# A change to a kernel

A Trainium2 kernel in raw Bass. Each change is traced through the code before it is run; then its result is given, and at the end why.

## The inputs

The reference program's inputs, by name, type and shape:

~~~text
x: float32 [4, 512, 128]
ctx_1024: float32 [4, 32, 128]
L0_xattn_Wq: float32 [128, 128]
L0_xattn_Wk: float32 [128, 128]
L0_xattn_Wv: float32 [128, 128]
L0_xattn_gru_wih: float32 [384, 128]
L0_xattn_gru_whh: float32 [384, 128]
L0_xattn_gru_bih: float32 [384]
L0_xattn_gru_bhh: float32 [384]
L0_xattn_slot_norm_w: float32 [128]
L0_xattn_input_norm_w: float32 [128]
L0_ffn_Wg: float32 [128, 8]
L0_ffn_W1: float32 [8, 128, 512]
L0_ffn_W2: float32 [8, 512, 128]
~~~

## The kernel

This version passes the check below. Parts that the changes do not touch are left out, as marked.

~~~python
import concourse.bass as bass
from concourse import mybir
from contextlib import ExitStack
def slot_attention_and_switch_ffn(
    nc: bass.Bass,
    x: bass.AP,
    ctx_in: bass.AP,
    Wq: bass.AP,
    Wk: bass.AP,
    Wv: bass.AP,
    wih: bass.AP,
    whh: bass.AP,
# ... lines 13 to 20 left out
):
# ... lines 22 to 27 left out
    P = 128
    B, N, D = x.shape
    M = ctx_in.shape[1]
    G3 = wih.shape[0]
    E = Wg.shape[1]
    H = W1.shape[2]
    CAP = N // E
    NG = 2
    BG = B // NG
    C = N // P
    CG = BG * C
# ... lines 39 to 46 stand in the diff
    EPS_LN = 1e-5
    SCALE = float(D) ** -0.5
    DROPPED = 1024.0
    ctx = ExitStack()
    with ctx:
        def sb(name, shape, dt=f32):
            return ctx.enter_context(nc.sbuf_tensor(name, shape, dt))
        def sem(name):
            return ctx.enter_context(nc.semaphore(name))
        def sems(name, n):
            return [sem(f"{name}{i}") for i in range(n)]
        x_tok = sb("x_tok", [P, B * C, D])
        xn_tok = sb("xn_tok", [P, B * C, D])
# ... lines 60 to 73 stand in the diff
        Wg_t = sb("Wg_t", [P, E])
        Wg_c = sb("Wg_c", [P, E])
        WkvT = sb("WkvT", [P, 2, D])
# ... lines 77 to 92 stand in the diff
        pair_iota = sb("pair_iota", [P, NP])
        rev = sb("rev", [P, CG, E])
        mhalf = sb("mhalf", [P, B * C])
        stats = sb("stats", [P, B * C, 6])
        mv = sb("mv", [P, B * C, 2])
# ... lines 98 to 122 stand in the diff
        lsum = sb("lsum", [P, B * C])
        gate = sb("gate", [P, B * C])
        first = sb("first", [P, B * C, E])
        fmax = sb("fmax", [P, B * C])
# ... lines 127 to 130 left out
        slot0 = sb("slot0", [P, B * C])
        slot = sb("slot", [P, B * C])
        slot_r = sb("slot_r", [P, B * C], f32r)
# ... lines 134 to 140 stand in the diff
        xln = x_tok
        srow = h2
        hid = [a[:, :, :].rearrange("p b n -> p (b n)").rearrange("p (e j s) -> p e j s", e=2, j=J)
               for a in (r_b, z_b)]
        xe = q_b[:, :, :].rearrange("p b n -> p (b n)").rearrange("p (e b c) -> p e b c", e=E, b=B)
        oT = d_b
        res = h
        bank = [ctx.enter_context(nc.psum_tensor(f"bank{i}", [P, N], f32)) for i in range(8)]
        RB, ZB, HB, XB = ([bank[4 * g + k] for g in range(NG)] for k in range(4))
        tok_bank = [bank[0], bank[1], bank[4], bank[5]]
        row_bank = [bank[2], bank[3], bank[6], bank[7]]
        logit_bank = [bank[2], bank[7]]
        pos_bank = [bank[3], bank[6]]
        hid_bank = [bank[2], bank[3]]
        y_bank = [bank[6], bank[7]]
        back_bank = [bank[2], bank[3], bank[6], bank[7]]
        x_in = sems("x_in", B)
        ctx_in_s, wkv_in, wq_in, wih_in, whh_in = (sem(n) for n in ("ctx_ld", "wkv_ld", "wq_ld", "wih_ld", "whh_ld"))
# ... lines 159 to 172 stand in the diff
        lgP, lgs, lmx, dl, lx, ls, gt, fi, fm, mk, posP, mp, pr, so, sl, slr = (
            sem(n) for n in ("lgP", "lgs", "lmx", "dl", "lx", "ls", "gt", "fi", "fm", "mk", "posP", "mp",
                             "pr", "so", "sl", "slr"))
        dsp, xeP, xeC, srP, srC, cmb, hidP, hidC, yP, yh, yl, accP, oTs, backP, fin = (
            sem(n) for n in ("dsp", "xeP", "xeC", "srP", "srC", "cmb", "hidP", "hidC", "yP", "yh", "yl",
                             "accP", "oTs", "backP", "fin"))
        block = ctx.enter_context(nc.Block())
        def batch(g, i):
            return BG * g + i
        @block.sync
        def _(sp):
# ... lines 184 to 188 left out
            for b in range(B):
                sp.wait_ge(fin, (b + 1) * C)
                sp.dma_start(out[b].rearrange("(c p) d -> p c d", p=P),
                             res[:, b, :].rearrange("p (c d) -> p c d", d=D)).then_inc(out_done[b], 16)
# ... lines 193 to 195 left out
        def _(pool):
            nc.gpsimd.memset(ident[:, :], 0.0).then_inc(pool_set, 1)
            nc.gpsimd.memset(tri[:, :], 1.0).then_inc(pool_set, 1)
            pool.wait_ge(pool_set, 2)
            nc.gpsimd.affine_select(out=ident[:, :], in_=ident[:, :], compare_op=ALU.not_equal, fill=1.0,
                                    base=0, pattern=[[-1, P]], channel_multiplier=1).then_inc(pool_set, 1)
            nc.gpsimd.affine_select(out=tri[:, :], in_=tri[:, :], compare_op=ALU.is_gt, fill=0.0,
                                    base=0, pattern=[[1, P]], channel_multiplier=-1).then_inc(pool_set, 1)
            nc.gpsimd.iota(slot_iota[:, :], [[1, N]], base=0, channel_multiplier=0,
                           allow_small_or_imprecise_dtypes=True).then_inc(pool_set, 1)
            nc.gpsimd.iota(pair_iota[:, :], [[P, NP]], base=0, channel_multiplier=1,
# ... lines 207 to 215 stand in the diff
            pool.wait_ge(crho, 1)
            nc.gpsimd.tensor_tensor(rho_c[:, :], rho_c[:, :], mhalf[:, 0:1], ALU.pow).then_inc(crho, 1)
            for b in range(B):
                cs = slice(b * C, (b + 1) * C)
                pool.wait_ge(xmv, (b + 1) * C)
                nc.gpsimd.tensor_scalar(rstd[:, cs], mv[:, cs, 1], 1.0, EPS_LN, ALU.mult, ALU.add).then_inc(xrstd, 1)
                pool.wait_ge(xrstd, 2 * b + 1)
                nc.gpsimd.tensor_tensor(rstd[:, cs], rstd[:, cs], mhalf[:, 0:C], ALU.pow).then_inc(xrstd, 1)
            def rho_step(g, t):
                s = S[g]
                pool.wait_ge(s["msT"], t + 1)
# ... lines 227 to 247 stand in the diff
                pool.wait_ge(x2mv, (b + 1) * C)
                nc.gpsimd.tensor_scalar(rstd[:, cs], mv[:, cs, 1], 1.0, EPS_LN, ALU.mult, ALU.add).then_inc(x2rs, 1)
                pool.wait_ge(x2rs, 2 * b + 1)
                nc.gpsimd.tensor_tensor(rstd[:, cs], rstd[:, cs], mhalf[:, 0:C], ALU.pow).then_inc(x2rs, 1)
                pool.wait_ge(xhi, b + 1)
                nc.gpsimd.tensor_tensor(x_lo[:, cs, :], xln[:, cs, :], x_hi[:, cs, :].bitcast(f32),
                                        ALU.subtract).then_inc(xlo, 1)
        @block.scalar
        def _(act):
            act.dma_start(ctx_t[:, :], ctx_in.rearrange("b m d -> (b m) d")).then_inc(ctx_in_s, 16)
            act.dma_start(rows[0:3, :], bih.rearrange("(a d) -> a d", d=D)).then_inc(rows_in, 16)
            act.dma_start(rows[3:6, :], bhh.rearrange("(a d) -> a d", d=D)).then_inc(rows_in, 16)
            act.dma_start(rows[6:7, :], slot_w.rearrange("(a d) -> a d", d=D)).then_inc(rows_in, 16)
            act.dma_start(rows[7:8, :], input_w.rearrange("(a d) -> a d", d=D)).then_inc(rows_in, 16)
            act.dma_start(Wk_t[:, :], Wk).then_inc(wkv_in, 16)
            act.dma_start(Wv_t[:, :], Wv).then_inc(wkv_in, 16)
            act.dma_start(Wq_t[:, :], Wq).then_inc(wq_in, 16)
            act.dma_start(whh_t[:, :, :], whh.rearrange("(a p) d -> p a d", p=P)).then_inc(whh_in, 16)
            act.dma_start(wih_t[:, :, :], wih.rearrange("(a p) d -> p a d", p=P)).then_inc(wih_in, 16)
            act.dma_start(Wg_t[:, :], Wg).then_inc(wg_in, 16)
            act.wait_ge(wtr, 2)
            nc.scalar.activation(WkvT[:, :, :], bank[0][:, 0:2 * P].rearrange("p (a d) -> p a d", d=D),
                                 ACT.Copy).then_inc(wtr_c, 1)
            act.wait_ge(wtr, 3)
            nc.scalar.activation(whhT[:, :], bank[2][:, 0:G3], ACT.Copy).then_inc(wtr_c, 1)
            act.wait_ge(wtr, 4)
            nc.scalar.activation(wihT[:, :], bank[1][:, 0:G3], ACT.Copy).then_inc(wtr_c, 1)
            def square(g, i, t):
                s, b = S[g], batch(g, i)
                act.wait_ge(s["h_ready"], BG * t + i + 1)
                nc.scalar.activation(h2[:, b, :], h[:, b, :], ACT.Square).then_inc(s["sq"], 1)
            for b in range(B):
                act.wait_ge(xnT, b + 1)
                nc.scalar.activation(h[:, b, :], bank[4 + b][:, :], ACT.Copy).then_inc(S[b // BG]["h_ready"], 1)
                square(b // BG, b % BG, 0)
            for b in range(B):
                act.wait_ge(xTp, b + 1)
                nc.scalar.activation(xT[:, b, :], bank[4 + b][:, :], ACT.Copy).then_inc(xTc, 1)
            def exps(g, t):
                s = S[g]
# ... lines 288 to 298 stand in the diff
                nc.scalar.activation(z_b[:, b, :], ZB[g][:, :], ACT.Tanh, bias=half_b[:, 1:2],
                                     scale=0.5).then_inc(s["tz"], 1)
            def candidate(g, i, t):
                s, b, k = S[g], batch(g, i), BG * t + i + 1
                act.wait_ge(s["q2"], k)
                nc.scalar.activation(n_b[:, b, :], q_b[:, b, :], ACT.Tanh, bias=cols[:, 2:3]).then_inc(s["n"], 1)
# ... lines 305 to 333 stand in the diff
                    cs = slice(b * C, (b + 1) * C)
                    act.wait_ge(x2P, b + 1)
                    nc.scalar.activation(x2_tok[:, cs, :], tok_bank[b][:, :].rearrange("p (c d) -> p c d", d=D),
                                         ACT.Copy).then_inc(x2c, 1)
                    act.wait_ge(x2ln, (b + 1) * C)
                    nc.scalar.activation(x_hi[:, cs, :], xln[:, cs, :], ACT.Copy).then_inc(xhi, 1)
# ... lines 340 to 342 left out
            for b in range(B):
                act.wait_ge(xeP, b + 1)
                nc.scalar.activation(xe[:, :, b, :], tok_bank[b][:, :].rearrange("p (e c) -> p e c", c=CAP),
                                     ACT.Copy).then_inc(xeC, 1)
                act.wait_ge(srP, b + 1)
                nc.scalar.activation(srow[:, b, :], row_bank[b][:, :], ACT.Copy).then_inc(srC, 1)
            def gelu(k):
                for e in range(2):
                    for half in range(2):
                        n = (2 * k + e) * 2 + half
                        act.wait_ge(hidP, n + 1)
                        dst = hid[k % 2][:, e, 2 * half:2 * half + 2, :]
                        if k >= 2:
                            act.wait_ge(yP, k - 1)
                        nc.scalar.activation(dst, hid_bank[half][:, :].rearrange("p (a s) -> p a s", s=B * CAP),
                                             ACT.Gelu_apprx_tanh).then_inc(hidC, 1)
            def y_high(k):
# ... lines 360 to 362 left out
                nc.scalar.activation(y_hi[:, k % 2, :, :], y_bank[k % 2][:, :].rearrange("p (b d) -> p b d", d=D),
                                     ACT.Copy).then_inc(yh, 1)
# ... lines 365 to 369 left out
            for b in range(B):
                act.wait_ge(accP, NP - 1 + b + 1)
                nc.scalar.activation(oT[:, b, :], tok_bank[b][:, :], ACT.Copy).then_inc(oTs, 1)
        @block.vector
        def _(dve):
            v = nc.vector
            v.memset(mean_w[:, :], 1.0 / D).then_inc(dve_set, 1)
# ... lines 377 to 389 stand in the diff
            def x_stats(b):
                dve.wait_ge(x_in[b], 16)
                for c in range(b * C, (b + 1) * C):
# ... lines 393 to 396 left out
            def x_norm(b):
                dve.wait_ge(xrstd, 2 * b + 2)
                for c in range(b * C, (b + 1) * C):
                    v.tensor_scalar(xn_tok[:, c, :], x_tok[:, c, :], mv[:, c, 0:1], rstd[:, c:c + 1],
                                    ALU.subtract, ALU.mult).then_inc(xnorm, 1)
            x_stats(0)
            dve.wait_ge(crho, 2)
            v.tensor_scalar(ctx_n[:, :], ctx_t[:, :], rho_c[:, 0:1], None, ALU.mult).then_inc(cnorm, 1)
# ... lines 405 to 407 left out
            v.tensor_copy(cols[:, :], bank[3][:, 0:8]).then_inc(m_c, 1)
            dve.wait_ge(m_c, 1)
            v.tensor_tensor(half_b[:, :], cols[:, 0:2], cols[:, 3:5], ALU.add).then_inc(m_c, 1)
            dve.wait_ge(wtr, 2)
            v.tensor_scalar(PnT[:, :], bank[3][:, 0:P], cols[:, 7:8], None, ALU.mult).then_inc(m_c, 1)
            dve.wait_ge(m_c, 3)
# ... lines 414 to 453 stand in the diff
                dve.wait_ge(s["denc"], t + 1)
# ... lines 455 to 464 stand in the diff
                v.scalar_tensor_tensor(out=q_b[:, b, :], in0=HB[g][:, :], scalar=cols[:, 5:6], in1=r_b[:, b, :],
                                       op0=ALU.add, op1=ALU.mult).then_inc(s["q"], 1)
                dve.wait_ge(s["q"], k)
                dve.wait_ge(s["xn"], k)
                v.tensor_tensor(q_b[:, b, :], q_b[:, b, :], XB[g][:, :], ALU.add).then_inc(s["q2"], 1)
# ... lines 470 to 510 stand in the diff
                dve.wait_ge(x2c, b + 1)
                for c in range(b * C, (b + 1) * C):
                    v.bn_stats(stats[:, c, :], x2_tok[:, c, :]).then_inc(x2st, 1)
# ... lines 514 to 516 left out
            def x2_norm(b):
                dve.wait_ge(x2rs, 2 * b + 2)
                for c in range(b * C, (b + 1) * C):
                    v.tensor_scalar(xln[:, c, :], x2_tok[:, c, :], mv[:, c, 0:1], rstd[:, c:c + 1],
                                    ALU.subtract, ALU.mult).then_inc(x2ln, 1)
            def route(g):
                gs = slice(g * CG, (g + 1) * CG)
                full = [P, CG, E]
                def wide(a):
                    return a[:, gs].unsqueeze(2).broadcast_to(full)
                dve.wait_ge(lgP, g + 1)
                dve.wait_ge(x2rs, 2 * BG * (g + 1))
                v.tensor_tensor(lg[:, gs, :], logit_bank[g][:, 0:CG * E].rearrange("p (c e) -> p c e", e=E),
                                wide(rstd), ALU.mult).then_inc(lgs, 1)
# ... lines 531 to 555 left out
                v.scalar_tensor_tensor(out=slot[:, gs], in0=slot0[:, gs], scalar=float(CAP * E), in1=over[:, gs],
                                       op0=ALU.add, op1=ALU.add).then_inc(sl, 1)
# ... lines 558 to 565 left out
            for g in range(NG):
                x2_stats(batch(g, 0))
                x2_norm(batch(g, 0))
                x2_stats(batch(g, 1))
                x2_norm(batch(g, 1))
                route(g)
                dispatch_hot(batch(g, 0))
                dispatch_hot(batch(g, 1))
            def combine_hot(k):
                if k >= 2:
# ... lines 576 to 582 stand in the diff
                if k >= 2:
                    dve.wait_ge(accP, k - 1)
                v.tensor_tensor(y_lo[:, k % 2, :, :], y_bank[k % 2][:, :].rearrange("p (b d) -> p b d", d=D),
                                y_hi[:, k % 2, :, :].bitcast(f32), ALU.subtract).then_inc(yl, 1)
# ... lines 587 to 589 left out
            for b in range(B):
                dve.wait_ge(backP, b + 1)
                for c in range(C):
                    n = b * C + c
                    v.scalar_tensor_tensor(out=res[:, b, c * D:(c + 1) * D], in0=back_bank[b][:, c * D:(c + 1) * D],
                                           scalar=gate[:, n:n + 1], in1=x2_tok[:, n, :],
                                           op0=ALU.mult, op1=ALU.add).then_inc(fin, 1)
        @block.tensor
        def _(pe):
            mm = nc.tensor.matmul
            tr = nc.tensor.transpose
            pe.wait_ge(pool_set, 4)
            pe.wait_ge(rows_in, 64)
            tr(bank[3][:, 0:8], rows[:, :], ident[0:8, 0:8]).then_inc(wtr, 1)
# ... lines 604 to 608 left out
            tr(bank[3][:, 0:P], ctx_n[:, :], ident[:, :]).then_inc(wtr, 1)
            pe.wait_ge(whh_in, 16)
            for a in range(3):
                last = tr(bank[2][:, a * P:(a + 1) * P], whh_t[:, a, :], ident[:, :])
            last.then_inc(wtr, 1)
            pe.wait_ge(wih_in, 16)
            for a in range(3):
                last = tr(bank[1][:, a * P:(a + 1) * P], wih_t[:, a, :], ident[:, :])
            last.then_inc(wtr, 1)
            def norm_T(b):
                pe.wait_ge(xnorm, (b + 1) * C)
                for c in range(C):
                    last = tr(bank[4 + b][:, c * P:(c + 1) * P], xn_tok[:, b * C + c, :], ident[:, :])
                last.then_inc(xnT, 1)
# ... lines 623 to 625 left out
            mm(bank[0][:, 0:B * M], WkvT[:, 0, :], PnT[:, :], start=True, stop=True)
            mm(bank[0][:, B * M:2 * B * M], WkvT[:, 1, :], PnT[:, :], start=True, stop=True).then_inc(kv_p, 1)
            norm_T(1)
# ... lines 629 to 665 stand in the diff
                if i > 0:
# ... lines 667 to 681 stand in the diff
                    last = tr(bank[4 + b][:, c * P:(c + 1) * P], x_tok[:, b * C + c, :], ident[:, :])
                last.then_inc(xTp, 1)
            def x2_back(b):
                g = b // BG
                pe.wait_ge(x2T, b + 1)
                for c in range(C):
                    last = tr(tok_bank[b][:, c * P:(c + 1) * P], xT[:, b, c * P:(c + 1) * P], ident[:, :])
                last.then_inc(x2P, 1)
                for c in range(C):
                    n = (b % BG) * C + c
                    last = mm(logit_bank[g][:, n * E:(n + 1) * E], xT[:, b, c * P:(c + 1) * P], Wg_c[:, :],
                              start=True, stop=True)
# ... lines 694 to 724 stand in the diff
                pe.wait_ge(mk, g + 1)
                m4 = mask[:, g * CG:(g + 1) * CG, :].rearrange("p (b c) e -> p b c e", c=C)
                o4 = pos_bank[g][:, 0:CG * E].rearrange("p (b c e) -> p b c e", c=C, e=E)
                for i in range(BG):
                    for k in range(1, C):
                        mm(o4[:, i, k:C, :].rearrange("p c e -> p (c e)"), ones_b[:, :],
                           m4[:, i, 0:C - k, :].rearrange("p c e -> p (c e)"), start=(i == 0 and k == 1),
                           stop=False, skip_group_check=True)
                last = mm(pos_bank[g][:, 0:CG * E], tri[:, :],
                          mask[:, g * CG:(g + 1) * CG, :].rearrange("p c e -> p (c e)"),
                          start=False, stop=True, skip_group_check=True)
                last.then_inc(posP, 1)
            def slot_rows(b):
                pe.wait_ge(slr, b // BG + 1)
                for c in range(C):
                    last = mm(row_bank[b][:, c * P:(c + 1) * P], slot_r[:, b * C + c:b * C + c + 1].broadcast_to([P, P]),
                              ident_r[:, :], start=True, stop=True)
                last.then_inc(srP, 1)
            def dispatch(b):
                pe.wait_ge(xlo, b + 1)
                pe.wait_ge(x2ln, (b + 1) * C)
                for c in range(C):
                    pe.wait_ge(dsp, b * C + c + 1)
                    for part in (x_hi, x_lo):
                        last = mm(tok_bank[b][:, :], part[:, b * C + c, :], disp[:, b % 2, c, :],
# ... lines 750 to 757 left out
            def up(k):
                for e in range(2):
                    ex_ = 2 * k + e
                    rhs = xe[:, ex_, :, :].rearrange("p b c -> p (b c)")
                    for half in range(2):
# ... lines 763 to 765 left out
                        for a in range(2):
                            j = 2 * half + a
                            last = mm(hid_bank[half][:, a * B * CAP:(a + 1) * B * CAP],
                                      W1_t[:, ex_, j * P:(j + 1) * P], rhs, start=True, stop=True)
                        last.then_inc(hidP, 1)
            def down(k):
# ... lines 772 to 774 left out
                for b in range(B):
                    for j in range(J):
                        for e in range(2):
                            last = mm(y_bank[k % 2][e * CAP:(e + 1) * CAP, b * D:(b + 1) * D],
                                      hid[k % 2][:, e, j, b * CAP:(b + 1) * CAP], W2_t[:, 2 * k + e, j, :],
                                      start=(j == 0), stop=(j == J - 1))
                last.then_inc(yP, 1)
            def combine(k):
                pe.wait_ge(yl, k + 1)
# ... lines 784 to 790 stand in the diff
            pe.wait_ge(w1_in, 16)
            pe.wait_ge(w2_in, 16)
            pe.wait_ge(xeC, B)
# ... lines 794 to 802 left out
            for b in range(B):
                pe.wait_ge(oTs, b + 1)
                for c in range(C):
                    last = tr(back_bank[b][:, c * P:(c + 1) * P], oT[:, b, c * P:(c + 1) * P], ident[:, :])
                last.then_inc(backP, 1)
# ... lines 808 to 826 left out
~~~

## The check

Each version is built for the chip and then run in the instruction-level simulator with its race detector on. The run must end, and the outputs must be finite and agree with the reference within bounds. A version can fail by a data race, a semaphore race, a deadlock, NaN or inf, wrong values, a read of memory that it has not written, or a refusal by the build. The simulator fills memory that was never written with NaN and refuses most reads of bytes that still belong to an earlier tile. The race detector takes semaphore waits and drains, with what follows from them, as order. Queue order serves between TensorE's matmuls and transposes, except in the row-tile case below; on another engine it does not order a compute instruction's write after an earlier compute instruction's read, whatever the distance. It also counts as data races, when nothing orders them, two engines on one PSUM bank and 32-partition quadrant, reads included; two matmuls from different row tiles of one tiling mode into one bank and quadrant; and two Pool instructions in which different Q7 cores both read or both write the same 16 partitions, the cores being counted from each operand's start partition. A wait on an engine's compute instruction covers its earlier compute instructions. Most reads of SBUF or PSUM bytes last written under another tensor's name are refused, padding included.

## Change 1, to the kernel above

~~~diff
--- before.py
+++ after.py
@@ -39,8 +39,10 @@
     J = H // P
     NP = E // 2
     KG = BG * M
+    NH = N // 2
+    HS = [(hf, i) for hf in range(2) for i in range(BG)]
     SQ = 32
-    NB = N // SQ
+    NB = NH // SQ
     ITERS = 3
     EPS_RMS = 1e-6
     EPS_ATT = 1e-6
@@ -60,14 +62,7 @@
         xT = sb("xT", [P, B, N])
         h = sb("h", [P, B, N])
         h2 = sb("h2", [P, B, N])
-        ctx_t = sb("ctx_t", [P, D])
-        ctx_n = sb("ctx_n", [P, D])
-        ctx_sq = sb("ctx_sq", [P, D])
         Wq_t = sb("Wq_t", [P, D])
-        Wk_t = sb("Wk_t", [P, D])
-        Wv_t = sb("Wv_t", [P, D])
-        wih_t = sb("wih_t", [P, 3, D])
-        whh_t = sb("whh_t", [P, 3, D])
         rows = sb("rows", [8, D])
         cols = sb("cols", [P, 8])
         half_b = sb("half_b", [P, 2])
@@ -77,16 +72,18 @@
         wihT = sb("wihT", [P, G3])
         whhT = sb("whhT", [P, G3])
         PnT = sb("PnT", [P, B * M])
-        kvT = sb("kvT", [P, 2, B * M])
+        kT = sb("kT", [P, B * M])
         Msc = sb("Msc", [P, B * M])
-        VW = [sb(f"VW{g}", [KG, G3]) for g in range(NG)]
+        VW = [sb(f"VW{b}", [P, G3], f32r) for b in range(B)]
         W1_t = sb("W1_t", [P, E, H])
         W2_t = sb("W2_t", [P, E, J, D])
         ident = sb("ident", [P, P])
         ident_r = sb("ident_r", [P, P], f32r)
         center = sb("center", [P, P])
         mean_w = sb("mean_w", [P, M])
-        block1 = sb("block1", [KG, KG])
+        block1 = sb("block1", [P, P])
+        fold = sb("fold", [P, P])
+        pick = sb("pick", [P, 2, 4, 4, M], f32r)
         tri = sb("tri", [P, P], bf16)
         ones_b = sb("ones_b", [P, P], bf16)
         slot_iota = sb("slot_iota", [P, N])
@@ -98,25 +95,34 @@
         rstd = sb("rstd", [P, B * C])
         ssq = sb("ssq", [P, 1])
         rho_c = sb("rho_c", [P, 1])
-        mse = [sb(f"mse{g}", [KG, NB]) for g in range(NG)]
-        rho = [sb(f"rho{g}", [KG, NB]) for g in range(NG)]
-        rhoT = [sb(f"rhoT{g}", [KG, N]) for g in range(NG)]
-        sc = [sb(f"sc{g}", [KG, N]) for g in range(NG)]
-        smax = [sb(f"smax{g}", [KG, 1]) for g in range(NG)]
-        nmax = [sb(f"nmax{g}", [KG, 1]) for g in range(NG)]
-        esum = [sb(f"esum{g}", [KG, 1]) for g in range(NG)]
-        einv = [sb(f"einv{g}", [KG, 1]) for g in range(NG)]
+        mse = [sb(f"mse{g}", [P, NB]) for g in range(NG)]
+        rho = [sb(f"rho{g}", [P, NB]) for g in range(NG)]
+        rhoT = [sb(f"rhoT{g}", [P, NH]) for g in range(NG)]
+        sc = [sb(f"sc{g}", [P, NH]) for g in range(NG)]
+        smax = [sb(f"smax{g}", [P, 1]) for g in range(NG)]
+        nmax = [sb(f"nmax{g}", [P, 1]) for g in range(NG)]
+        omax = [sb(f"omax{g}", [KG, 1]) for g in range(NG)]
+        esum = [sb(f"esum{g}", [P, 1]) for g in range(NG)]
+        einv = [sb(f"einv{g}", [P, 1]) for g in range(NG)]
         ex = sc
-        dlhs = [sb(f"dlhs{g}", [KG, KG]) for g in range(NG)]
-        denc = [sb(f"denc{g}", [KG, NB]) for g in range(NG)]
-        deni = [sb(f"deni{g}", [KG, NB]) for g in range(NG)]
-        attn = [sb(f"attn{g}", [KG, N]) for g in range(NG)]
+        dlhs = [sb(f"dlhs{g}", [P, P]) for g in range(NG)]
+        denc = [sb(f"denc{g}", [P, NB]) for g in range(NG)]
+        deni = [sb(f"deni{g}", [P, NB]) for g in range(NG)]
+        attn = [sb(f"attn{g}", [P, NH]) for g in range(NG)]
+        at_hi = [sb(f"at_hi{g}", [P, NH], f32r) for g in range(NG)]
+        at_lo = [sb(f"at_lo{g}", [P, NH], f32r) for g in range(NG)]
         msT = attn
+        at4 = sb("at4", [P, B, N], f32r)
         r_b = sb("r_b", [P, B, N])
         z_b = sb("z_b", [P, B, N])
         q_b = sb("q_b", [P, B, N])
         n_b = sb("n_b", [P, B, N])
         d_b = sb("d_b", [P, B, N])
+        wih_t = n_b[:, 0, 0:G3].rearrange("p (a d) -> p a d", d=D)
+        whh_t = n_b[:, 1, 0:G3].rearrange("p (a d) -> p a d", d=D)
+        Wk_t, Wv_t = n_b[:, 2, 0:D], n_b[:, 2, D:2 * D]
+        ctx_t, ctx_n, ctx_sq = (n_b[:, 3, k * D:(k + 1) * D] for k in range(3))
+        v4 = q_b[:, :, 0:P]
         lg = sb("lg", [P, B * C, E])
         lmax = sb("lmax", [P, B * C])
         lex = sb("lex", [P, B * C, E])
@@ -134,7 +140,7 @@
         x_hi = sb("x_hi", [P, B * C, D], f32r)
         x_lo = sb("x_lo", [P, B * C, D], f32r)
         disp = sb("disp", [P, 2, C, N], f32r)
-        comb = sb("comb", [P, 2, B, N], f32r)
+        comb = [at4, sb("comb", [P, B, N], f32r)]
         y_hi = sb("y_hi", [P, 2, B, D], f32r)
         y_lo = sb("y_lo", [P, 2, B, D], f32r)
         x2_tok = xn_tok
@@ -159,14 +165,14 @@
         rows_in, wg_in = sem("rows_ld"), sem("wg_ld")
         w1_in, w2_in = sem("w1_ld"), sem("w2_ld")
         out_done = sems("out_done", B)
-        pool_set, dve_set = sem("pool_set"), sem("dve_set")
+        pool_set, dve_set, fold_set, pick_set = (sem(n) for n in ("pool_set", "dve_set", "fold_set", "pick_set"))
         xstat, xmv, xrstd, xnorm, xnT, hinit, xTp, xTc = (
             sem(n) for n in ("xstat", "xmv", "xrstd", "xnorm", "xnT", "hinit", "xTp", "xTc"))
         cssq, crho, cnorm, wtr, wtr_c, kv_p, kv_c, m_p, m_c, vw_p, vw_c = (
             sem(n) for n in ("cssq", "crho", "cnorm", "wtr", "wtr_c", "kv_p", "kv_c", "m_p", "m_c", "vw_p", "vw_c"))
         names = ["h_ready", "sq", "ms", "msT", "mse", "rho", "rhoT", "smax", "nmax", "exp", "einv",
-                 "dlhs", "den", "denT", "denc", "deni", "rdT", "attn",
-                 "rh", "xn", "zp", "tr", "r", "q", "q2", "tz", "n", "d", "e"]
+                 "dlhs", "den", "denT", "denc", "deni", "rdT", "attn", "omax", "fmx", "fold", "ahi", "alo",
+                 "st", "at4", "rh", "xn", "zp", "tr", "r", "q", "q2", "tz", "z", "zh", "n", "c"]
         S = [{k: sem(f"{k}_{'AB'[g]}") for k in names} for g in range(NG)]
         x2T, x2P, x2st, x2mv, x2rs, x2ln, x2c, xhi, xlo = (
             sem(n) for n in ("x2T", "x2P", "x2st", "x2mv", "x2rs", "x2ln", "x2c", "xhi", "xlo"))
@@ -207,9 +213,12 @@
                            allow_small_or_imprecise_dtypes=True).then_inc(pool_set, 1)
             nc.gpsimd.iota(rev[:, :, :], [[0, CG], [-1, E]], base=E, channel_multiplier=0,
                            allow_small_or_imprecise_dtypes=True).then_inc(pool_set, 1)
-            def rsqrt(dst, src, eps, wait_sem, wait_val, mid, done, done_val, mh):
-                pool.wait_ge(wait_sem, wait_val)
-                nc.gpsimd.tensor_scalar(dst, src, eps, None, ALU.add).then_inc(mid, 1)
+            for k in range(2):
+                nc.gpsimd.tensor_copy(fold[:, k * KG:(k + 1) * KG], ident[:, 0:KG]).then_inc(fold_set, 1)
+            pool.wait_ge(fold_set, 2)
+            for k in range(2):
+                nc.gpsimd.tensor_tensor(fold[:, k * KG:(k + 1) * KG], fold[:, k * KG:(k + 1) * KG],
+                                        ident[:, KG:P], ALU.add).then_inc(fold_set, 1)
             pool.wait_ge(dve_set, 5)
             pool.wait_ge(cssq, 1)
             nc.gpsimd.tensor_scalar(rho_c[:, :], ssq[:, :], 1.0 / D, EPS_RMS, ALU.mult, ALU.add).then_inc(crho, 1)
@@ -227,21 +236,21 @@
                 nc.gpsimd.tensor_scalar(mse[g][:, :], msT[g][:, :].rearrange("p (j q) -> p j q", q=SQ)[:, :, 0],
                                         1.0, EPS_RMS, ALU.mult, ALU.add).then_inc(s["mse"], 1)
                 pool.wait_ge(s["mse"], t + 1)
-                nc.gpsimd.tensor_tensor(rho[g][:, :], mse[g][:, :], mhalf[0:KG, 0:NB], ALU.pow).then_inc(s["rho"], 1)
+                nc.gpsimd.tensor_tensor(rho[g][:, :], mse[g][:, :], mhalf[:, 0:NB], ALU.pow).then_inc(s["rho"], 1)
             def gru_step(g, i, t):
                 s, b, k = S[g], batch(g, i), BG * t + i + 1
-                pool.wait_ge(s["tr"], k)
-                nc.gpsimd.tensor_scalar(r_b[:, b, :], r_b[:, b, :], 0.5, 0.5, ALU.mult, ALU.add).then_inc(s["r"], 1)
-                pool.wait_ge(s["n"], k)
-                nc.gpsimd.tensor_tensor(d_b[:, b, :], h[:, b, :], n_b[:, b, :], ALU.subtract).then_inc(s["d"], 1)
+                pool.wait_ge(s["tz"], k)
+                nc.gpsimd.tensor_scalar(d_b[:, b, :], z_b[:, b, :], 0.5, 0.5, ALU.mult, ALU.add).then_inc(s["z"], 1)
+                pool.wait_ge(s["z"], k)
+                nc.gpsimd.tensor_tensor(d_b[:, b, :], d_b[:, b, :], h[:, b, :], ALU.mult).then_inc(s["zh"], 1)
             rho_step(0, 0)
             for t in range(ITERS):
+                rho_step(1, t)
                 gru_step(0, 0, t)
-                rho_step(1, t)
                 gru_step(0, 1, t)
-                gru_step(1, 0, t)
                 if t + 1 < ITERS:
                     rho_step(0, t + 1)
+                gru_step(1, 0, t)
                 gru_step(1, 1, t)
             for b in range(B):
                 cs = slice(b * C, (b + 1) * C)
@@ -288,11 +297,17 @@
                 act.wait_ge(s["nmax"], t + 1)
                 nc.scalar.activation(ex[g][:, :], sc[g][:, :], ACT.Exp, bias=nmax[g][:, 0:1],
                                      accum_out=esum[g][:, 0:1]).then_inc(s["exp"], 1)
+            def spread(g, i, t):
+                s, k = S[g], BG * t + i + 1
+                act.wait_ge(s["st"], k)
+                nc.scalar.activation(at4[:, batch(g, i), :], XB[g][:, :], ACT.Copy).then_inc(s["at4"], 1)
             def reset(g, i, t):
                 s, b, k = S[g], batch(g, i), BG * t + i + 1
                 act.wait_ge(s["rh"], k)
                 nc.scalar.activation(r_b[:, b, :], RB[g][:, :], ACT.Tanh, bias=half_b[:, 0:1],
                                      scale=0.5).then_inc(s["tr"], 1)
+                act.wait_ge(s["tr"], k)
+                nc.scalar.activation(r_b[:, b, :], r_b[:, b, :], ACT.Copy, bias=0.5, scale=0.5).then_inc(s["r"], 1)
             def update(g, i, t):
                 s, b, k = S[g], batch(g, i), BG * t + i + 1
                 act.wait_ge(s["zp"], k)
@@ -305,29 +320,23 @@
             act.wait_ge(m_c, 4)
             exps(0, 0)
             for t in range(ITERS):
-                reset(0, 0, t)
-                update(0, 0, t)
-                candidate(0, 0, t)
-                if t + 1 < ITERS:
-                    square(0, 0, t + 1)
-                reset(0, 1, t)
-                exps(1, t)
-                update(0, 1, t)
-                candidate(0, 1, t)
-                if t + 1 < ITERS:
-                    square(0, 1, t + 1)
-                reset(1, 0, t)
-                update(1, 0, t)
-                candidate(1, 0, t)
-                if t + 1 < ITERS:
-                    square(1, 0, t + 1)
-                reset(1, 1, t)
-                if t + 1 < ITERS:
-                    exps(0, t + 1)
-                update(1, 1, t)
-                candidate(1, 1, t)
-                if t + 1 < ITERS:
-                    square(1, 1, t + 1)
+                for g in range(NG):
+                    spread(g, 0, t)
+                    spread(g, 1, t)
+                    reset(g, 0, t)
+                    update(g, 0, t)
+                    candidate(g, 0, t)
+                    if g == 0:
+                        exps(1, t)
+                    elif t + 1 < ITERS:
+                        exps(0, t + 1)
+                    if t + 1 < ITERS:
+                        square(g, 0, t + 1)
+                    reset(g, 1, t)
+                    update(g, 1, t)
+                    candidate(g, 1, t)
+                    if t + 1 < ITERS:
+                        square(g, 1, t + 1)
             for g in range(NG):
                 for i in range(BG):
                     b = batch(g, i)
@@ -377,13 +386,19 @@
             v.memset(ones_b[:, :], 1.0).then_inc(dve_set, 1)
             v.memset(block1[:, :], 0.0).then_inc(dve_set, 1)
             dve.wait_ge(dve_set, 3)
-            for i in range(BG):
+            for i in range(P // M):
                 last = v.memset(block1[i * M:(i + 1) * M, i * M:(i + 1) * M], 1.0)
             last.then_inc(dve_set, 1)
             v.memset(mhalf[:, :], -0.5).then_inc(dve_set, 1)
             dve.wait_ge(pool_set, 4)
             v.tensor_scalar(center[:, :], ident[:, :], -1.0 / D, None, ALU.add).then_inc(dve_set, 1)
             v.tensor_copy(ident_r[:, :], ident[:, :]).then_inc(dve_set, 1)
+            v.memset(pick[:, :, :, :, :].bitcast(f32), 0.0).then_inc(pick_set, 1)
+            dve.wait_ge(pick_set, 1)
+            for part in range(2):
+                for rep in range(2):
+                    v.tensor_copy(pick[:, part, :, 2 * rep + part, :],
+                                  ident[:, :].rearrange("p (a m) -> p a m", m=M)).then_inc(pick_set, 1)
             dve.wait_ge(ctx_in_s, 16)
             v.tensor_tensor_reduce(out=ctx_sq[:, :], in0=ctx_t[:, :], in1=ctx_t[:, :], scale=1.0, scalar=0.0,
                                    op0=ALU.mult, op1=ALU.add, accum_out=ssq[:, 0:1]).then_inc(cssq, 1)
@@ -414,40 +429,53 @@
             v.tensor_scalar(half_b[:, :], half_b[:, :], 0.5, None, ALU.mult).then_inc(m_c, 1)
             x_norm(1)
             dve.wait_ge(kv_p, 1)
-            v.tensor_copy(kvT[:, :, :], bank[0][:, 0:2 * B * M].rearrange("p (a m) -> p a m", a=2)).then_inc(kv_c, 1)
+            v.tensor_copy(kT[:, :], bank[0][:, 0:B * M]).then_inc(kv_c, 1)
+            v.tensor_copy(v4[:, :, :].rearrange("p b (s m) -> p b s m", m=M),
+                          bank[0][:, B * M:2 * B * M].rearrange("p (b m) -> p b m", m=M).unsqueeze(2)
+                          .broadcast_to([P, B, P // M, M])).then_inc(kv_c, 1)
             x_stats(2)
             dve.wait_ge(m_p, 1)
             v.tensor_scalar(Msc[:, :], bank[3][:, 0:B * M], cols[:, 6:7], SCALE, ALU.mult, ALU.mult).then_inc(m_c, 1)
             v.tensor_copy(Wg_c[:, :], bank[3][:, 256:256 + E]).then_inc(m_c, 1)
             x_stats(3)
             x_norm(2)
-            for g in range(NG):
-                dve.wait_ge(vw_p, g + 1)
-                v.tensor_copy(VW[g][:, :], bank[1 + g][0:KG, 0:G3]).then_inc(vw_c, 1)
+            for b in range(B):
+                dve.wait_ge(vw_p, b + 1)
+                bk = bank[(1, 2)[b % 2]]
+                v.tensor_copy(VW[b][:, :], bk[:, 0:G3]).then_inc(vw_c, 1)
+                dve.wait_ge(vw_c, 2 * b + 1)
+                v.tensor_tensor(VW[b][2 * M:P, :], bk[2 * M:P, 0:G3], VW[b][2 * M:P, :].bitcast(f32),
+                                ALU.subtract).then_inc(vw_c, 1)
             x_norm(3)
+            def squares(g, t):
+                dve.wait_ge(S[g]["ms"], t + 1)
+                v.transpose(msT[g][:, :], HB[g][:, 0:NH]).then_inc(S[g]["msT"], 1)
             def scores(g, t):
                 s = S[g]
-                dve.wait_ge(s["ms"], t + 1)
-                v.transpose(msT[g][:, :], HB[g][0:KG, :]).then_inc(s["msT"], 1)
                 dve.wait_ge(s["rho"], t + 1)
                 v.transpose(rhoT[g][:, :].rearrange("p (j q) -> p j q", q=SQ),
-                            rho[g][:, :].unsqueeze(2).broadcast_to([KG, NB, SQ])).then_inc(s["rhoT"], 1)
+                            rho[g][:, :].unsqueeze(2).broadcast_to([P, NB, SQ])).then_inc(s["rhoT"], 1)
                 dve.wait_ge(s["rhoT"], t + 1)
-                v.tensor_tensor_reduce(out=sc[g][:, :], in0=RB[g][0:KG, :], in1=rhoT[g][:, :], scale=1.0,
+                v.tensor_tensor_reduce(out=sc[g][:, :], in0=RB[g][:, 0:NH], in1=rhoT[g][:, :], scale=1.0,
                                        scalar=-3.0e38, op0=ALU.mult, op1=ALU.max,
                                        accum_out=smax[g][:, 0:1]).then_inc(s["smax"], 1)
                 dve.wait_ge(s["smax"], t + 1)
-                v.tensor_scalar(nmax[g][:, :], smax[g][:, :], -1.0, None, ALU.mult).then_inc(s["nmax"], 1)
+                v.tensor_scalar(omax[g][:, :], smax[g][KG:P, :], -1.0, None, ALU.mult).then_inc(s["omax"], 1)
+                dve.wait_ge(s["omax"], t + 1)
+                v.scalar_tensor_tensor(out=nmax[g][0:KG, :], in0=smax[g][0:KG, :], scalar=-1.0, in1=omax[g][:, :],
+                                       op0=ALU.mult, op1=ALU.min).then_inc(s["fmx"], 1)
+                dve.wait_ge(s["fmx"], t + 1)
+                v.tensor_copy(nmax[g][KG:P, :], nmax[g][0:KG, :]).then_inc(s["nmax"], 1)
             def softmax_scale(g, t):
                 s = S[g]
-                dve.wait_ge(s["exp"], t + 1)
-                v.reciprocal(einv[g][:, :], esum[g][:, :]).then_inc(s["einv"], 1)
+                dve.wait_ge(s["fold"], t + 1)
+                v.reciprocal(einv[g][:, :], XB[g][:, 0:1]).then_inc(s["einv"], 1)
                 dve.wait_ge(s["einv"], t + 1)
                 v.tensor_scalar(dlhs[g][:, :], block1[:, :], einv[g][:, 0:1], None, ALU.mult).then_inc(s["dlhs"], 1)
             def attention(g, t):
                 s = S[g]
                 dve.wait_ge(s["den"], t + 1)
-                v.transpose(msT[g][:, :], XB[g][0:KG, :]).then_inc(s["denT"], 1)
+                v.transpose(msT[g][:, :], XB[g][:, 0:NH]).then_inc(s["denT"], 1)
                 dve.wait_ge(s["denT"], t + 1)
                 v.tensor_scalar(denc[g][:, :], msT[g][:, :].rearrange("p (j q) -> p j q", q=SQ)[:, :, 0],
                                 EPS_ATT, None, ALU.add).then_inc(s["denc"], 1)
@@ -455,10 +483,15 @@
                 v.reciprocal(deni[g][:, :], denc[g][:, :]).then_inc(s["deni"], 1)
                 dve.wait_ge(s["deni"], t + 1)
                 v.transpose(rhoT[g][:, :].rearrange("p (j q) -> p j q", q=SQ),
-                            deni[g][:, :].unsqueeze(2).broadcast_to([KG, NB, SQ])).then_inc(s["rdT"], 1)
+                            deni[g][:, :].unsqueeze(2).broadcast_to([P, NB, SQ])).then_inc(s["rdT"], 1)
                 dve.wait_ge(s["rdT"], t + 1)
                 v.scalar_tensor_tensor(out=attn[g][:, :], in0=ex[g][:, :], scalar=einv[g][:, 0:1],
                                        in1=rhoT[g][:, :], op0=ALU.mult, op1=ALU.mult).then_inc(s["attn"], 1)
+                dve.wait_ge(s["attn"], t + 1)
+                v.tensor_copy(at_hi[g][:, :], attn[g][:, :]).then_inc(s["ahi"], 1)
+                dve.wait_ge(s["ahi"], t + 1)
+                v.tensor_tensor(at_lo[g][:, :], attn[g][:, :], at_hi[g][:, :].bitcast(f32),
+                                ALU.subtract).then_inc(s["alo"], 1)
             def gru_in(g, i, t):
                 s, b, k = S[g], batch(g, i), BG * t + i + 1
                 dve.wait_ge(s["r"], k)
@@ -470,41 +503,40 @@
             def gru_out(g, i, t):
                 s, b, k = S[g], batch(g, i), BG * t + i + 1
                 dve.wait_ge(s["tz"], k)
-                dve.wait_ge(s["d"], k)
-                v.scalar_tensor_tensor(out=d_b[:, b, :], in0=z_b[:, b, :], scalar=1.0, in1=d_b[:, b, :],
-                                       op0=ALU.add, op1=ALU.mult).then_inc(s["e"], 1)
-                dve.wait_ge(s["e"], k)
-                v.scalar_tensor_tensor(out=h[:, b, :], in0=d_b[:, b, :], scalar=0.5, in1=n_b[:, b, :],
+                dve.wait_ge(s["n"], k)
+                v.scalar_tensor_tensor(out=n_b[:, b, :], in0=z_b[:, b, :], scalar=-1.0, in1=n_b[:, b, :],
+                                       op0=ALU.add, op1=ALU.mult).then_inc(s["c"], 1)
+                dve.wait_ge(s["c"], k)
+                dve.wait_ge(s["zh"], k)
+                v.scalar_tensor_tensor(out=h[:, b, :], in0=n_b[:, b, :], scalar=-0.5, in1=d_b[:, b, :],
                                        op0=ALU.mult, op1=ALU.add).then_inc(s["h_ready"], 1)
             def final_x(g, i):
                 b = batch(g, i)
                 dve.wait_ge(xTc, b + 1)
                 dve.wait_ge(S[g]["h_ready"], BG * ITERS + i + 1)
                 v.tensor_tensor(xT[:, b, :], xT[:, b, :], h[:, b, :], ALU.add).then_inc(x2T, 1)
+            squares(0, 0)
             scores(0, 0)
             softmax_scale(0, 0)
             attention(0, 0)
             for t in range(ITERS):
-                gru_in(0, 0, t)
-                gru_out(0, 0, t)
-                scores(1, t)
-                gru_in(0, 1, t)
-                softmax_scale(1, t)
-                gru_out(0, 1, t)
-                attention(1, t)
-                if t + 1 == ITERS:
-                    final_x(0, 0)
-                    final_x(0, 1)
-                gru_in(1, 0, t)
-                gru_out(1, 0, t)
-                if t + 1 < ITERS:
-                    scores(0, t + 1)
-                gru_in(1, 1, t)
-                if t + 1 < ITERS:
-                    softmax_scale(0, t + 1)
-                gru_out(1, 1, t)
-                if t + 1 < ITERS:
-                    attention(0, t + 1)
+                for g in range(NG):
+                    og, ot = (1, t) if g == 0 else (0, t + 1)
+                    if ot < ITERS:
+                        squares(og, ot)
+                    else:
+                        final_x(0, 0)
+                        final_x(0, 1)
+                    gru_in(g, 0, t)
+                    if ot < ITERS:
+                        scores(og, ot)
+                    gru_out(g, 0, t)
+                    gru_in(g, 1, t)
+                    if ot < ITERS:
+                        softmax_scale(og, ot)
+                    gru_out(g, 1, t)
+                    if ot < ITERS:
+                        attention(og, ot)
             final_x(1, 0)
             final_x(1, 1)
             def x2_stats(b):
@@ -576,7 +608,7 @@
                     dve.wait_ge(accP, k - 1)
                 for b in range(B):
                     dve.wait_ge(srC, b + 1)
-                    v.tensor_scalar(comb[:, k % 2, b, :], srow[:, b, :], pair_iota[:, k:k + 1], None,
+                    v.tensor_scalar(comb[k % 2][:, b, :], srow[:, b, :], pair_iota[:, k:k + 1], None,
                                     ALU.is_equal).then_inc(cmb, 1)
             def y_low(k):
                 dve.wait_ge(yh, k + 1)
@@ -629,37 +661,62 @@
             pe.wait_ge(wq_in, 16)
             pe.wait_ge(wg_in, 16)
             pe.wait_ge(dve_set, 7)
-            pe.wait_ge(kv_c, 1)
-            mm(bank[3][:, 0:B * M], Wq_t[:, :], kvT[:, 0, :], start=True, stop=True)
+            pe.wait_ge(kv_c, 2)
+            mm(bank[3][:, 0:B * M], Wq_t[:, :], kT[:, :], start=True, stop=True)
             mm(bank[3][:, 256:256 + E], center[:, :], Wg_t[:, :], start=True, stop=True).then_inc(m_p, 1)
             pe.wait_ge(wtr_c, 3)
-            for g in range(NG):
-                mm(bank[1 + g][0:KG, 0:G3], kvT[:, 1, g * KG:(g + 1) * KG], wihT[:, :],
+            for b in range(B):
+                if b >= 2:
+                    pe.wait_ge(vw_c, 2 * (b - 1))
+                mm(bank[(1, 2)[b % 2]][:, 0:G3], v4[:, b, :], wihT[:, :],
                    start=True, stop=True).then_inc(vw_p, 1)
             norm_T(2)
             norm_T(3)
             def scores(g, t):
                 s = S[g]
                 pe.wait_ge(s["h_ready"], BG * (t + 1))
-                for i in range(BG):
-                    b = batch(g, i)
-                    mm(RB[g][i * M:(i + 1) * M, :], Msc[:, b * M:(b + 1) * M], h[:, b, :], start=True, stop=True)
+                for hf, i in HS:
+                    b, p = batch(g, i), hf * KG + i * M
+                    mm(RB[g][p:p + M, 0:NH], Msc[:, b * M:(b + 1) * M], h[:, b, hf * NH:(hf + 1) * NH],
+                       start=True, stop=True)
                 pe.wait_ge(s["sq"], BG * (t + 1))
-                for i in range(BG):
-                    b = batch(g, i)
-                    last = mm(HB[g][i * M:(i + 1) * M, :], mean_w[:, :], h2[:, b, :], start=True, stop=True)
+                for hf, i in HS:
+                    b, p = batch(g, i), hf * KG + i * M
+                    last = mm(HB[g][p:p + M, 0:NH], mean_w[:, :], h2[:, b, hf * NH:(hf + 1) * NH],
+                              start=True, stop=True)
                 last.then_inc(s["ms"], 1)
+            def exp_sums(g, t):
+                s = S[g]
+                pe.wait_ge(s["exp"], t + 1)
+                mm(XB[g][:, 0:1], fold[:, :], esum[g][:, 0:1], start=True, stop=True).then_inc(s["fold"], 1)
             def denominators(g, t):
                 s = S[g]
                 pe.wait_ge(s["dlhs"], t + 1)
-                mm(XB[g][0:KG, :], dlhs[g][:, :], ex[g][:, :], start=True, stop=True).then_inc(s["den"], 1)
+                mm(XB[g][:, 0:NH], dlhs[g][:, :], ex[g][:, :], start=True, stop=True).then_inc(s["den"], 1)
+            def four_sets(g, i, t):
+                s = S[g]
+                if i == 0:
+                    pe.wait_ge(s["alo"], t + 1)
+                else:
+                    pe.wait_ge(s["at4"], BG * t + i)
+                for hf in range(2):
+                    for part, a in enumerate((at_hi[g], at_lo[g])):
+                        last = mm(XB[g][:, hf * NH:(hf + 1) * NH],
+                                  pick[:, part, hf * BG + i, :, :].rearrange("p s m -> p (s m)"), a[:, :],
+                                  start=(part == 0), stop=(part == 1))
+                last.then_inc(s["st"], 1)
             def from_slots(g, i, t):
+                from_slots_r(g, i, t)
+                from_slots_nz(g, i, t)
+            def from_slots_r(g, i, t):
                 s, b = S[g], batch(g, i)
                 if i == 0:
                     pe.wait_ge(s["smax"], t + 1)
                 else:
                     pe.wait_ge(s["tr"], BG * t + i)
                 mm(RB[g][:, :], whhT[:, 0:P], h[:, b, :], start=True, stop=False)
+            def from_slots_nz(g, i, t):
+                s, b = S[g], batch(g, i)
                 if i > 0:
                     pe.wait_ge(s["q"], BG * t + i)
                 mm(HB[g][:, :], whhT[:, 2 * P:3 * P], h[:, b, :], start=True, stop=True)
@@ -667,15 +724,16 @@
                     pe.wait_ge(s["tz"], BG * t + i)
                 mm(ZB[g][:, :], whhT[:, P:2 * P], h[:, b, :], start=True, stop=False)
             def from_attention(g, i, t):
-                s = S[g]
-                pe.wait_ge(s["attn"], t + 1)
-                w = VW[g][i * M:(i + 1) * M, :]
-                a = attn[g][i * M:(i + 1) * M, :]
+                s, b = S[g], batch(g, i)
+                pe.wait_ge(s["at4"], BG * t + i + 1)
+                w, a = VW[b], at4[:, b, :]
                 mm(RB[g][:, :], w[:, 0:P], a, start=False, stop=True).then_inc(s["rh"], 1)
-                if i > 0:
+                mm(ZB[g][:, :], w[:, P:2 * P], a, start=False, stop=True).then_inc(s["zp"], 1)
+                if i == 0:
+                    pe.wait_ge(s["at4"], BG * (t + 1))
+                else:
                     pe.wait_ge(s["q2"], BG * t + i)
                 mm(XB[g][:, :], w[:, 2 * P:3 * P], a, start=True, stop=True).then_inc(s["xn"], 1)
-                mm(ZB[g][:, :], w[:, P:2 * P], a, start=False, stop=True).then_inc(s["zp"], 1)
             def x_T(b):
                 pe.wait_ge(S[b // BG]["h_ready"], b % BG + 1)
                 for c in range(C):
@@ -694,31 +752,36 @@
                 if b % BG == BG - 1:
                     last.then_inc(lgP, 1)
             pe.wait_ge(m_c, 6)
-            pe.wait_ge(vw_c, 2)
+            pe.wait_ge(vw_c, 2 * B)
+            pe.wait_ge(fold_set, 4)
+            pe.wait_ge(pick_set, 5)
             scores(0, 0)
             for b in range(B):
                 x_T(b)
+            exp_sums(0, 0)
+            from_slots_r(0, 0, 0)
             denominators(0, 0)
+            from_slots_nz(0, 0, 0)
             for t in range(ITERS):
-                from_slots(0, 0, t)
-                from_attention(0, 0, t)
-                if t == 0:
-                    pe.wait_ge(xTc, B)
-                scores(1, t)
-                from_slots(0, 1, t)
-                from_attention(0, 1, t)
-                denominators(1, t)
-                from_slots(1, 0, t)
-                from_attention(1, 0, t)
-                if t + 1 < ITERS:
-                    scores(0, t + 1)
-                else:
-                    x2_back(0)
-                    x2_back(1)
-                from_slots(1, 1, t)
-                from_attention(1, 1, t)
-                if t + 1 < ITERS:
-                    denominators(0, t + 1)
+                for g in range(NG):
+                    og, ot = (1, t) if g == 0 else (0, t + 1)
+                    four_sets(g, 0, t)
+                    if g == 0 and t == 0:
+                        pe.wait_ge(xTc, B)
+                    if ot < ITERS:
+                        scores(og, ot)
+                    four_sets(g, 1, t)
+                    from_attention(g, 0, t)
+                    if ot == ITERS:
+                        x2_back(0)
+                        x2_back(1)
+                    from_slots(g, 1, t)
+                    from_attention(g, 1, t)
+                    if ot < ITERS:
+                        exp_sums(og, ot)
+                        from_slots_r(og, 0, ot)
+                        denominators(og, ot)
+                        from_slots_nz(og, 0, ot)
             x2_back(2)
             x2_back(3)
             def positions(g):
@@ -784,7 +847,7 @@
                 pe.wait_ge(cmb, (k + 1) * B)
                 for b in range(B):
                     for part in (y_hi, y_lo):
-                        last = mm(tok_bank[b][:, :], part[:, k % 2, b, :], comb[:, k % 2, b, :],
+                        last = mm(tok_bank[b][:, :], part[:, k % 2, b, :], comb[k % 2][:, b, :],
                                   start=(k == 0 and part is y_hi), stop=(k == NP - 1 and part is y_lo))
                     if k == NP - 1 or b == B - 1:
                         last.then_inc(accP, 1)
~~~

### Trace

1. The diff, in order.
   - Constants: NH=256, HS, and NB=8 (was 16).
   - ctx_t/ctx_n/ctx_sq, Wk_t/Wv_t, wih_t and whh_t become views of n_b. v4 becomes a view of q_b.
   - kT replaces kvT. VW is now four [128,384] f32r tiles. block1 grows; fold and pick are new.
   - Softmax tiles become [128, 256]. omax, at_hi, at_lo and at4 are new. comb[0] is at4.
   - Semaphores: fold_set and pick_set are new, and each group has more names.
   - Pool: fold is built, gru_step now computes z*h, and rho_step is reordered.
   - ACT: spread is new, reset has a second pass, and the loop is reordered.
   - DVE: pick, v4, VW hi/lo, squares, max folding, at_hi/at_lo, a new gru_out and a new loop.
   - PE: VW per batch, 4-quadrant scores, exp_sums, four_sets, split from_slots, reordered from_attention and a new loop.

2. Space. Added per partition: VW +3072, pick 4096, at_hi/at_lo 4096, fold 512, block1 256, and small items. Removed: the views 5632, kvT 512, sc/rhoT/attn 6144. at4 plus comb equals the old comb. Growth is about nil. Semaphores per group go from 29 to 37.

3. Views in n_b: could candidate overwrite wih_t too early? ACT waits `wtr` 3 and 4 before copying whhT and wihT, so PE has read n_b[:,0] and n_b[:,1]. The ctx_n transpose precedes these on PE. Candidate comes later on ACT. All writes are under the name n_b. v4 is read by the VW matmuls. q_b is next written after `r`, which comes from PE work issued after them. Both are ordered.

4. VW on PE and DVE. b=0 uses bank 1 and b=1 uses bank 2. b=2 waits vw_c 2 (both VW0 operations), and b=3 waits vw_c 4. DVE waits 2b+1 before subtracting. The final PE wait is 8 = 2*B. v4 holds v four times, so rows 0-63 hold the high part and rows 64-127 the residue. in0 is PSUM and in1 SBUF, both starting at partition 64, which is legal.

5. pick. `pick_set` gets 1 from the memset and 4 from the copies, which makes 5. Section s holds part s%2, so at4 rows are hi, lo, hi, lo. Against VW rows hi, hi, lo, lo this sums all four products. Block a = hf*BG+i matches partition hf*64+i*32. The values agree.

6. Scores. p runs over 0, 64, 32, 96 for (hf,i) = (0,0), (1,0)-order variants; HS gives (0,0)→0, (0,1)→32, (1,0)→64, (1,1)→96. These are legal column positions. The Trainium skill's PSUM page says a start clears bits over the bank and the written quadrants only, so these outputs do not disturb each other. The two halves in four_sets share a bank, but each group is complete before the next start.

7. Does a DVE write follow an unwaited read?
   - omax is read under `fmx`, which is waited.
   - nmax is read under `nmax` and covered through ACT exp and PE fold.
   - rhoT is covered by smax and attn.
   - attn as msT is read by at_lo under `alo`. PE waits alo before scores raises `ms`, and squares waits `ms`.
   - at_hi and at_lo are rewritten after `den`, behind four_sets on PE.
   - einv is covered by attn.

   None is open.

8. XB[g]. exp_sums writes column 0. DVE reads it for einv. denominators waits dlhs, which DVE issues after waiting einv. DVE reads under denT, later alo. four_sets(0) waits alo. ACT spreads, and four_sets(1) waits at4 2t+1. from_attention(0) waits 2t+2, and (1) waits q2. At t=0, bank 3 is freed by m_c 6 and bank 7 by xTc 4. No conflict.

9. GRU. With u=tanh, d=(0.5u+0.5)h and n=(u-1)n, so h=-0.5n+d, which is correct. Pool waits tz, then z. DVE waits c and zh. ACT waits tr before its second pass. h is rewritten after tz and n, whose PE producers follow the h matmuls. Ordered.

10. Deadlock, t=0, g=0. PE runs four_sets, scores(1,0), four_sets(1), from_attention. ACT spreads both, then reset, update, candidate, exps(1). DVE runs squares(1,0), gru_in, then scores(1,0), which needs rho. Pool runs rho_step(1,0) first. exp_sums follows from_attention(0,1), and softmax_scale follows gru_in(0,1). At g=1, Pool runs rho_step(0,t+1) before gru_step(1,0), matching DVE. At the last trip t=2, g=1, final_x raises x2T before x2_back. No cycle.

11. fold on Pool. `affine_select(out=ident...)` raises pool_set to 3. Then come tri, slot_iota, pair_iota and rev. Next is `nc.gpsimd.tensor_copy(fold[:, k * KG:(k + 1) * KG], ident[:, 0:KG])`. Is the read of ident ordered after the write? The last Pool wait is `pool.wait_ge(pool_set, 2)`, which precedes the affine_select. `pool.wait_ge(fold_set, 2)` comes after both copies, so it covers only the later add. The hunk prints the lines from rev to the copies without a gap, so no wait on pool_set 3 lies between. Other readers of ident, on DVE and PE, wait pool_set 4.

12. Does Pool queue order serve for this? The check takes waits and drains as order and grants queue order between TensorE's matmuls and transposes, except in the row-tile case. The Trainium skill's GPSIMD page says completion does not hold back the next Pool instruction, though its stale-byte case involves a different core, and here each core reads its own 16 partitions. The printed Pool code waits before each other own-result read, as with mse then pow. Four intervening instructions give distance, not a wait. The pair is therefore unordered by the check's own terms. Were near distance tolerated, the values would still be right.

13. Weighing. Banks, counts, loops and arithmetic close. The open place is the first read of ident by the fold copies, present on every schedule at the kernel's start. The forecast is a data race report there. The remaining doubt is whether the detector accepts a read after an earlier write on the same Pool cores.

Verdict before the run: it fails with a data race (chance of passing: 36 in 100).

### Result

The version failed with a data race.

~~~text
RaceCondition: Single-core race (core 0)
READ(ident) without proper synchronization with prior op WRITE(ident) which is Pool instruction #8, but this READ is only synchronized with Pool instructions through #6.
Prior Instruction I-75 :  PL TensorScalarAffineSelect out=[dt.float32@ident_set:[[128, 128], [1, 128]]] in=[R[Pool_val_1065353216_76], dt.float32@ident_set:[[128, 128], [1, 128]]] base=0 pattern=[[-1, 128]] channel_multiplier=1 compare_op=AluOpType.not_equal fill_value=nan  update:S[pool_set]++1
Current Instruction I-82 :  PL TensorCopy out=[dt.float32@fold_set:[[128, 128], [1, 64]]] in=[dt.float32@ident_set:[[128, 128], [1, 64]]]  update:S[fold_set]++1
~~~

## Trying a fix

Step 11 found this fault: `READ(ident)` is the first `fold` copy (I-82), `WRITE(ident)` the `affine_select` that is Pool #8 and raises `pool_set` to 3, while Pool stands synchronized only through #6. The repair supplies a Pool wait on that count before both copies.

~~~diff
--- before.py
+++ after.py
@@ -215,4 +215,5 @@
                            allow_small_or_imprecise_dtypes=True).then_inc(pool_set, 1)
             for k in range(2):
+                pool.wait_ge(pool_set, 3)
                 nc.gpsimd.tensor_copy(fold[:, k * KG:(k + 1) * KG], ident[:, 0:KG]).then_inc(fold_set, 1)
             pool.wait_ge(fold_set, 2)
~~~

Two memsets and the `affine_select` on `ident` make count 3, all ahead of the wait, so it cannot deadlock. The later `pool_set` increments come from the same engine after the counted ones, so they are safe. The adds read `ident` behind the same wait. No space or count changes. A second fault hidden by this early stop, in the reordered loops or the high and low parts, is the remaining risk; the printed handshakes show none. Chance of passing: 85 in 100.

The patched version passed the check.

The run confirms that the added wait cures the reported fault; the patched version was not run on a chip. All of change 1 is kept. Count 3 is exactly the write of `ident`, and the wait gives up only Pool's freedom to start the first `fold` copy before it. Inside the loop the wait runs twice, and the second is already satisfied; one wait above `for k in range(2):` would also serve.

## Why change 1 failed

The check takes waits and drains as order; on Pool, program order does not order a read after an earlier write. The passing kernel has no `fold`, and its readers of `ident` on other engines wait.

Harm on a chip is not run and unclear: each Q7 core reads partitions it wrote, with four Pool instructions between the write and the first copy. The stale bytes that the GPSIMD page measures are in partitions that a different core wrote.

The trace in hindsight. The forecast was right. Steps 11 and 12 decided it and hold, the count of four intervening instructions included. False: step 6, "p runs over 0, 64, 32, 96"; `HS` has `hf` outside, so the order is 0, 32, 64, 96, as that step's own list then gives. The recounted numbers of the other steps hold: `vw_c` waits 2, 4 and 8, `pick_set` 5, 29 to 37 semaphores per group. The result settles the doubt left in step 13: the detector does not accept this same-engine read. The patched version passes, so the conclusions of steps 3 to 10 meet no objection from the check.

To carry over. When a change adds an instruction that reads what an earlier instruction of the same engine wrote, and the engine is not TensorE, look for a wait or drain on that engine between the two. The wait may be on the write itself, on a later compute instruction of that engine, or on another engine's work that itself waited for the write. A wait that only another engine makes, or one after the new read, does not order it for the check.
